# A change to a kernel

A Trainium2 kernel in Tile for eight cores. Each change is traced through the code before it is run; then its result is given, and at the end why.

## The inputs

From the reference program:

~~~python
kernel_name = 'mk_xattn_seq_d2_seqx_r4_2575f5'
~~~

The reference program's inputs, by name, type and shape, before any split over the cores:

~~~text
x: bfloat16 [16, 256, 512]
ctx_2048: bfloat16 [16, 256, 512]
L0_xattn_theta_w: bfloat16 [128, 256]
L0_xattn_theta_b: bfloat16 [128]
L0_xattn_phi_w: bfloat16 [128, 256]
L0_xattn_phi_b: bfloat16 [128]
L0_xattn_g_w: bfloat16 [128, 256]
L0_xattn_g_b: bfloat16 [128]
L0_xattn_w_w: bfloat16 [256, 128]
L0_xattn_w_b: bfloat16 [256]
L0_xattn_bn_gamma: bfloat16 [256]
L0_xattn_bn_beta: bfloat16 [256]
L0_xattn_bn_mean: bfloat16 [256]
L0_xattn_bn_var: bfloat16 [256]
L1_xattn_Wq: bfloat16 [32, 256]
L1_xattn_bq: bfloat16 [32]
L1_xattn_Wk: bfloat16 [32, 256]
L1_xattn_bk: bfloat16 [32]
L1_xattn_Wv: bfloat16 [256, 256]
L1_xattn_bv: bfloat16 [256]
~~~

## The kernel

This version passes the check below.

~~~python
import concourse.bass as bass
import concourse.tile as tile
from concourse import mybir
from concourse import replica_groups as rg
from concourse.masks import make_identity
BF = mybir.dt.bfloat16
F32 = mybir.dt.float32
ALU = mybir.AluOpType
ACTF = mybir.ActivationFunctionType
AX = mybir.AxisListType
ET = mybir.EngineType
NB = 2
C = 256
N = 512
EPS = 1e-5
def input_shard_spec():
    s = (("core_a", "core_b", "hbm"), None, None)
    return {"x": s, "ctx_2048": s}
def kernel(tc, ins, outs):
    nc = tc.nc
    out = outs[0]
    psum_space = bass.MemoryType.PSUM
    with (
        tc.tile_pool(name="const", bufs=1) as cp,
        tc.tile_pool(name="ps", bufs=8, space=psum_space) as pp,
        tc.manual_schedule(engines={ET.PE, ET.DVE, ET.Activation, ET.SP, ET.Pool}),
    ):
        def bank(shape, dt=F32):
            return pp.tile(shape, dt, name="bank", tag="bank")
        c2 = [cp.tile([128, 2, N], BF, name=f"c2_{b}") for b in range(NB)]
        xt = [cp.tile([128, 2, N], BF, name=f"xt_{b}") for b in range(NB)]
        xb = [cp.tile([128, 2, N], F32, name=f"xb_{b}") for b in range(NB)]
        phi_n = cp.tile([128, C], BF, name="phi_n")
        g_n = cp.tile([128, C], BF, name="g_n")
        th_n = cp.tile([128, C], BF, name="th_n")
        wv_n = cp.tile([128, 2, C], BF, name="wv_n")
        ww_n = cp.tile([128, 2, 128], BF, name="ww_n")
        wq_n = cp.tile([32, C], BF, name="wq_n")
        wk_n = cp.tile([128, C], BF, name="wk_n")
        pgb = cp.tile([128, 2, 128], BF, name="pgb")
        vc = cp.tile([128, 16], BF, name="vc")
        ident = cp.tile([128, 128], BF, name="ident")
        junk = cp.tile([128, 512], BF, name="junk")
        rx = [[cp.tile([128, 7, 2, 256], BF, name=f"rx_{b}_{h}") for h in range(2)] for b in range(NB)]
        V_TH, V_BQ, V_BK, V_VAR, V_GAM, V_BET, V_MEAN, V_WB, V_BV = 0, 1, 2, 3, 5, 7, 9, 11, 13
        ctx, x = ins["ctx_2048"], ins["x"]
        def big(src, b):
            return src[b, :, :].rearrange("(t p) n -> p t n", p=128)
        def col(eng, where, nm):
            eng.dma_start(out=vc[:, where:where + 2], in_=ins[nm][:].rearrange("(t p) -> p t", p=128))
        nc.vector.memset(junk[:], 0.0)
        warm_act = cp.tile([128, 8], F32, name="warm_act")
        nc.sync.dma_start(out=phi_n[:], in_=ins["L0_xattn_phi_w"][:, :])
        nc.scalar.dma_start(out=g_n[:], in_=ins["L0_xattn_g_w"][:, :])
        nc.sync.dma_start(out=c2[0][:], in_=big(ctx, 0))
        nc.scalar.dma_start(out=wk_n[:], in_=ins["L1_xattn_Wk"][:, :].partition_broadcast(4))
        nc.scalar.activation(out=warm_act[:], in_=junk[:, 0:8], func=ACTF.Exp)
        nc.sync.dma_start(out=ww_n[:], in_=ins["L0_xattn_w_w"][:, :].rearrange("(t p) c -> p t c", p=128))
        nc.sync.dma_start(out=xt[0][:], in_=big(x, 0))
        nc.sync.dma_start(out=wq_n[:], in_=ins["L1_xattn_Wq"][:, :])
        nc.sync.dma_start(out=th_n[:], in_=ins["L0_xattn_theta_w"][:, :])
        nc.sync.dma_start(out=wv_n[:], in_=ins["L1_xattn_Wv"][:, :].rearrange("(t p) c -> p t c", p=128))
        nc.sync.dma_start(out=c2[1][:], in_=big(ctx, 1))
        nc.sync.dma_start(out=xt[1][:], in_=big(x, 1))
        make_identity(nc, ident[:])
        col(nc.gpsimd, V_VAR, "L0_xattn_bn_var")
        col(nc.gpsimd, V_GAM, "L0_xattn_bn_gamma")
        nc.gpsimd.dma_start(out=pgb[:, 0, :], in_=ins["L0_xattn_phi_b"][:].partition_broadcast(128))
        nc.gpsimd.dma_start(out=pgb[:, 1, :], in_=ins["L0_xattn_g_b"][:].partition_broadcast(128))
        nc.gpsimd.dma_start(out=vc[:, V_TH:V_TH + 1], in_=ins["L0_xattn_theta_b"][:].unsqueeze(1))
        for r in range(4):
            nc.gpsimd.dma_start(out=vc[32 * r:32 * r + 32, V_BK:V_BK + 1], in_=ins["L1_xattn_bk"][:].unsqueeze(1))
        for r in range(4):
            nc.gpsimd.dma_start(out=vc[32 * r:32 * r + 32, V_BQ:V_BQ + 1], in_=ins["L1_xattn_bq"][:].unsqueeze(1))
        col(nc.gpsimd, V_WB, "L0_xattn_w_b")
        col(nc.gpsimd, V_MEAN, "L0_xattn_bn_mean")
        col(nc.gpsimd, V_BET, "L0_xattn_bn_beta")
        col(nc.gpsimd, V_BV, "L1_xattn_bv")
        wj = bank([128, 512])
        for _ in range(7):
            nc.tensor.matmul(wj[:], lhsT=junk[:, 0:128], rhs=junk[:], start=True, stop=True)
        wpg = cp.tile([128, 2, 256], BF, name="wpg")
        wvT = cp.tile([128, 2, 256], BF, name="wvT")
        wthT = cp.tile([128, 2, 128], BF, name="wthT")
        wqT = cp.tile([128, 2, 32], BF, name="wqT")
        wkT = cp.tile([128, 2, 128], BF, name="wkT")
        wsT = cp.tile([128, 256], BF, name="wsT")
        Z = cp.tile([128, 32], BF, name="Z")
        ws_n = cp.tile([128, 2, 128], BF, name="ws_n")
        s_ = cp.tile([128, 2], F32, name="s_")
        mhalf = cp.tile([128, 2], F32, name="mhalf")
        vpe = cp.tile([128, 2], F32, name="vpe")
        cvec = cp.tile([128, 2], F32, name="cvec")
        cvb = cp.tile([128, 2], BF, name="cvb")
        fb = cp.tile([128, 2], F32, name="fb")
        bq2 = cp.tile([128, 1], F32, name="bq2")
        CS = [slice(0, 128), slice(128, 256)]
        def tposes(pairs):
            t = bank([128, len(pairs), 128], BF)
            for i, src in enumerate(pairs):
                k = src.shape[0]
                nc.tensor.transpose(t[:, i, 0:k], src, ident[0:k, 0:k])
            return t
        t_pg = tposes([phi_n[:, CS[0]], g_n[:, CS[0]], phi_n[:, CS[1]], g_n[:, CS[1]]])
        nc.vector.tensor_copy(out=wpg[:].rearrange("p a b -> p (a b)"), in_=t_pg[:].rearrange("p a b -> p (a b)"))
        t_k = tposes([wk_n[:, CS[0]], wk_n[:, CS[1]]])
        nc.scalar.copy(out=wkT[:], in_=t_k[:])
        nc.gpsimd.memset(mhalf[:], -0.5)
        nc.gpsimd.tensor_scalar(vpe[:], vc[:, V_VAR:V_VAR + 2], EPS, None, op0=ALU.add)
        nc.gpsimd.tensor_tensor(out=s_[:], in0=vpe[:], in1=mhalf[:], op=ALU.pow)
        nc.gpsimd.tensor_tensor(out=s_[:], in0=s_[:], in1=vc[:, V_GAM:V_GAM + 2], op=ALU.mult)
        nc.gpsimd.tensor_tensor(out=cvec[:], in0=vc[:, V_WB:V_WB + 2], in1=vc[:, V_MEAN:V_MEAN + 2], op=ALU.subtract)
        nc.gpsimd.tensor_tensor(out=cvec[:], in0=cvec[:], in1=s_[:], op=ALU.mult)
        nc.gpsimd.tensor_tensor(out=cvec[:], in0=cvec[:], in1=vc[:, V_BET:V_BET + 2], op=ALU.add)
        nc.gpsimd.tensor_copy(out=cvb[:], in_=cvec[:])
        nc.gpsimd.tensor_tensor(out=fb[:], in0=cvec[:], in1=vc[:, V_BV:V_BV + 2], op=ALU.add)
        for b in range(NB):
            for cc in range(2):
                nc.gpsimd.tensor_scalar(xb[b][:, cc, :], xt[b][:, cc, :], fb[:, cc:cc + 1], None, op0=ALU.add)
        def per_batch(shape, dt, name):
            return [cp.tile(shape, dt, name=f"{name}_{b}") for b in range(NB)]
        pgT = per_batch([128, 4, 256], BF, "pgT")
        vT = per_batch([128, 4, 256], BF, "vT")
        kr = per_batch([128, N], BF, "kr")
        th = per_batch([128, N], BF, "th")
        MT = per_batch([128, 128], BF, "MT")
        QA = per_batch([128, 32], BF, "QA")
        A = per_batch([128, 256], BF, "A")
        qp = per_batch([128, 128], BF, "qp")
        E = per_batch([128, 4, N], BF, "E")
        ETt = per_batch([128, 4, N], BF, "ET")
        o = [[cp.tile([128, 2, 256], BF, name=f"o_{b}_{h}") for h in range(2)] for b in range(NB)]
        nmax = [[cp.tile([128, 1], F32, name=f"nm_{b}_{i}") for i in range(4)] for b in range(NB)]
        ssum = [[cp.tile([128, 1], F32, name=f"ss_{b}_{i}") for i in range(4)] for b in range(NB)]
        rs = [[cp.tile([128, 1], F32, name=f"rs_{b}_{i}") for i in range(4)] for b in range(NB)]
        st = {}
        def pe_pg(b, mp):
            ps = bank([128, 2, 256])
            for mi in range(2):
                m = mp * 2 + mi
                for cc in range(2):
                    nc.tensor.matmul(ps[:, mi, :], lhsT=c2[b][:, cc, m * 128:(m + 1) * 128],
                                     rhs=wpg[:, cc, :], start=cc == 0, stop=cc == 1)
            nc.vector.tensor_tensor(
                out=pgT[b][:, mp * 2:mp * 2 + 2, :], in0=ps[:],
                in1=pgb[:].rearrange("p a b -> p (a b)").unsqueeze(1).to_broadcast([128, 2, 256]), op=ALU.add)
        def pe_v(b, mp):
            ps = bank([128, 2, 256])
            for mi in range(2):
                m = mp * 2 + mi
                for cc in range(2):
                    nc.tensor.matmul(ps[:, mi, :], lhsT=c2[b][:, cc, m * 128:(m + 1) * 128],
                                     rhs=wvT[:, cc, :], start=cc == 0, stop=cc == 1)
            nc.scalar.copy(out=vT[b][:, mp * 2:mp * 2 + 2, :], in_=ps[:])
        def pe_k(b):
            ps = bank([128, N])
            for cc in range(2):
                nc.tensor.matmul(ps[:], lhsT=wkT[:, cc, :], rhs=c2[b][:, cc, :], start=cc == 0, stop=cc == 1)
            nc.scalar.activation(out=kr[b][:], in_=ps[:], func=ACTF.Identity, bias=vc[:, V_BK:V_BK + 1])
        def pe_th(b):
            ps = bank([128, N])
            for cc in range(2):
                nc.tensor.matmul(ps[:], lhsT=wthT[:, cc, :], rhs=xt[b][:, cc, :], start=cc == 0, stop=cc == 1)
            nc.scalar.activation(out=th[b][:], in_=ps[:], func=ACTF.Identity, bias=vc[:, V_TH:V_TH + 1])
        def pe_M(b):
            ps = bank([128, 128])
            for m in range(4):
                nc.tensor.matmul(ps[:], lhsT=pgT[b][:, m, 128:256], rhs=pgT[b][:, m, 0:128], start=m == 0, stop=m == 3)
            nc.vector.tensor_scalar(MT[b][:], ps[:], 1.0 / N, None, op0=ALU.mult)
        def pe_QA(b):
            ps = bank([128, 32])
            nc.tensor.matmul(ps[:], lhsT=MT[b][:], rhs=Z[:], start=True, stop=True)
            nc.vector.tensor_copy(out=QA[b][:], in_=ps[:])
        def pe_A(b):
            ps = bank([128, 256])
            nc.tensor.matmul(ps[:], lhsT=MT[b][:], rhs=wsT[:], start=True, stop=True)
            nc.scalar.copy(out=A[b][:], in_=ps[:])
        def pe_q(b):
            ps = bank([128, 128])
            for i in range(4):
                for cc in range(2):
                    nc.tensor.matmul(ps[32 * i:32 * i + 32, :], lhsT=wqT[:, cc, :], rhs=xt[b][:, cc, i * 128:(i + 1) * 128],
                                     start=cc == 0, stop=False, tile_position=(0, 32 * i))
            for i in range(4):
                nc.tensor.matmul(ps[32 * i:32 * i + 32, :], lhsT=QA[b][:], rhs=th[b][:, i * 128:(i + 1) * 128],
                                 start=False, stop=True, tile_position=(0, 32 * i))
            nc.vector.tensor_scalar(qp[b][:], ps[:], bq2[:], None, op0=ALU.add)
        def pe_S(b):
            tiles = []
            for i in range(4):
                ps = bank([128, N])
                r = slice(32 * i, 32 * i + 32)
                nc.tensor.matmul(ps[:], lhsT=qp[b][r, :], rhs=kr[b][r, :], start=True, stop=True, tile_position=(32 * i, 0))
                tiles.append(ps)
            st["S", b] = tiles
        def smax(b, i):
            ps = st["S", b][i]
            nc.vector.tensor_reduce(out=nmax[b][i][:], in_=ps[:], axis=AX.X, op=ALU.max, negate=True)
            nc.scalar.activation(out=E[b][:, i, :], in_=ps[:], func=ACTF.Exp, bias=nmax[b][i][:], accum_out=ssum[b][i][:])
        def norm(b, i):
            nc.vector.reciprocal(out=rs[b][i][:], in_=ssum[b][i][:])
            nc.vector.tensor_scalar(E[b][:, i, :], E[b][:, i, :], rs[b][i][:], None, op0=ALU.mult)
            ps = bank([128, 4, 128], BF)
            for j in range(4):
                nc.tensor.transpose(ps[:, j, :], E[b][:, i, j * 128:(j + 1) * 128], ident[:])
            st["T", b, i] = ps
        def evT(b, i, eng):
            cp_ = nc.vector.tensor_copy if eng == "v" else nc.scalar.copy
            cp_(out=ETt[b][:, :, i * 128:(i + 1) * 128], in_=st["T", b, i][:])
        def pe_wy(b, h):
            ps = bank([128, 2, 256])
            st["O", b, h] = ps
            for cc in range(2):
                nc.tensor.matmul(ps[:, cc, :], lhsT=A[b][:, CS[cc]], rhs=th[b][:, h * 256:(h + 1) * 256],
                                 start=cc == 0, stop=False, skip_group_check=True)
        def pe_av(b, i):
            h, ii = divmod(i, 2)
            ps = st["O", b, h]
            for cc in range(2):
                for j in range(4):
                    nc.tensor.matmul(ps[:, cc, ii * 128:(ii + 1) * 128], lhsT=vT[b][:, j, CS[cc]],
                                     rhs=ETt[b][:, j, i * 128:(i + 1) * 128], start=False, stop=j == 3, skip_group_check=True)
        def final(b, h):
            nc.vector.tensor_tensor(out=o[b][h][:], in0=st["O", b, h][:], in1=xb[b][:, :, h * 256:(h + 1) * 256], op=ALU.add)
        pe_pg(0, 0)
        pe_pg(0, 1)
        pe_k(0)
        t_q = tposes([wq_n[:, CS[0]], wq_n[:, CS[1]]])
        nc.scalar.copy(out=wqT[:], in_=t_q[:, :, 0:32])
        t_th = tposes([th_n[:, CS[0]], th_n[:, CS[1]]])
        nc.scalar.copy(out=wthT[:], in_=t_th[:])
        for t in range(2):
            nc.vector.tensor_scalar(ws_n[:, t, :], ww_n[:, t, :], s_[:, t:t + 1], None, op0=ALU.mult)
        pz = bank([128, 32])
        for t in range(2):
            nc.tensor.matmul(pz[:], lhsT=ws_n[:, t, :], rhs=wqT[:, t, :], start=t == 0, stop=t == 1)
        nc.vector.tensor_copy(out=Z[:], in_=pz[:])
        pe_M(0)
        pe_th(0)
        pe_QA(0)
        pbq = bank([128, 1])
        for r in range(4):
            for t in range(2):
                nc.tensor.matmul(pbq[32 * r:32 * r + 32, :], lhsT=wqT[:, t, :], rhs=cvb[:, t:t + 1], start=t == 0, stop=t == 1,
                                 tile_position=(0, 32 * r))
        nc.vector.tensor_scalar(bq2[:], pbq[:], vc[:, V_BQ:V_BQ + 1], None, op0=ALU.add)
        t_w = tposes([ws_n[:, 0, :], ws_n[:, 1, :]])
        nc.scalar.copy(out=wsT[:], in_=t_w[:].rearrange("p a b -> p (a b)"))
        t_v = tposes([wv_n[:, 0, CS[0]], wv_n[:, 1, CS[0]], wv_n[:, 0, CS[1]], wv_n[:, 1, CS[1]]])
        nc.scalar.copy(out=wvT[:].rearrange("p a b -> p (a b)"), in_=t_v[:].rearrange("p a b -> p (a b)"))
        pe_q(0)
        pe_S(0)
        smax(0, 0)
        smax(0, 1)
        pe_v(0, 0)
        smax(0, 2)
        pe_v(0, 1)
        pe_A(0)
        norm(0, 0)
        smax(0, 3)
        evT(0, 0, "v")
        pe_pg(1, 0)
        norm(0, 1)
        pe_wy(0, 0)
        pe_av(0, 0)
        evT(0, 1, "v")
        pe_pg(1, 1)
        norm(0, 2)
        pe_av(0, 1)
        evT(0, 2, "v")
        final(0, 0)
        norm(0, 3)
        pe_wy(0, 1)
        pe_av(0, 2)
        pe_k(1)
        evT(0, 3, "v")
        pe_M(1)
        pe_th(1)
        pe_av(0, 3)
        pe_QA(1)
        final(0, 1)
        pe_A(1)
        pe_q(1)
        pe_S(1)
        smax(1, 0)
        pe_v(1, 0)
        smax(1, 1)
        pe_v(1, 1)
        smax(1, 2)
        norm(1, 0)
        smax(1, 3)
        evT(1, 0, "v")
        norm(1, 1)
        pe_wy(1, 0)
        pe_av(1, 0)
        evT(1, 1, "v")
        norm(1, 2)
        pe_av(1, 1)
        evT(1, 2, "v")
        final(1, 0)
        norm(1, 3)
        pe_wy(1, 1)
        pe_av(1, 2)
        evT(1, 3, "v")
        pe_av(1, 3)
        final(1, 1)
        outv = out[:, :, :].rearrange("(r b) (t p) n -> p b r t n", b=NB, p=128)
        pieces = [(b, h) for b in range(NB) for h in range(2)]
        with tc.collective(replica_groups=[list(range(8))], shared_outs=[rx[b][h][:] for b, h in pieces], sems=8) as cl:
            for arm in tc.SwitchCoreId(engines=[ET.Pool, ET.SP], n=128):
                rank = arm.logical % 8
                base = arm.logical - rank
                if rank == 0:
                    cl.wait_entry_barrier(synchronizes=[rx[b][h][:] for b, h in pieces])
                    for pi, (b, h) in enumerate(pieces):
                        ns = slice(h * 256, (h + 1) * 256)
                        nc.sync.dma_start(out=outv[:, b, 0, :, ns], in_=o[b][h][:])
                        for grp, (lo, hi) in enumerate(((1, 4), (4, 8))):
                            inc = sum(rg.get_cc_xor_peer_info(base + r, r).peer_dma_mask.bit_count() for r in range(lo, hi))
                            cl.wait_inc(cl.sems[pi * 2 + grp], inc, acquire=[rx[b][h][:, lo - 1:hi - 1, :, :]])
                            for t in range(2):
                                nc.sync.dma_start(out=outv[:, b, lo:hi, t, ns], in_=rx[b][h][:, lo - 1:hi - 1, t, :])
                else:
                    info = rg.get_cc_xor_peer_info(arm.logical, rank)
                    for pi, (b, h) in enumerate(pieces):
                        cl.remote_dma(rx[b][h][:, rank - 1, :, :], o[b][h][:], remote_sem=cl.sems[pi * 2 + (0 if rank < 4 else 1)],
                                      pid=info.peer_pid, routing_id=info.peer_routing_id, dma_engine_mask=info.peer_dma_mask)
~~~

## The check

Each version is built for the chip and then run in the instruction-level simulator with its race detector on. The run must end, and the outputs must be finite and agree with the reference within bounds. A version can fail by a data race, a semaphore race, a deadlock, NaN or inf, wrong values, a read of memory that it has not written, or a refusal by the build. The simulator fills memory that was never written with NaN and refuses most reads of bytes that still belong to an earlier tile. Tile gives a tile its slot at its first write; tiles of one tag take their slots in the order in which the code first writes them, while other ready work may be reordered; a deadlock over slots is found when the kernel is built.

## Change 1, to the kernel above

~~~diff
--- before.py
+++ after.py
@@ -22,14 +22,15 @@
     psum_space = bass.MemoryType.PSUM
     with (
         tc.tile_pool(name="const", bufs=1) as cp,
-        tc.tile_pool(name="ps", bufs=8, space=psum_space) as pp,
+        tc.tile_pool(name="ps", bufs=7, space=psum_space) as pp,
+        tc.tile_pool(name="po", bufs=1, space=psum_space) as ppo,
         tc.manual_schedule(engines={ET.PE, ET.DVE, ET.Activation, ET.SP, ET.Pool}),
     ):
         def bank(shape, dt=F32):
             return pp.tile(shape, dt, name="bank", tag="bank")
         c2 = [cp.tile([128, 2, N], BF, name=f"c2_{b}") for b in range(NB)]
+        xb = [cp.tile([128, 2, N], F32, name=f"xb_{b}") for b in range(NB)]
         xt = [cp.tile([128, 2, N], BF, name=f"xt_{b}") for b in range(NB)]
-        xb = [cp.tile([128, 2, N], F32, name=f"xb_{b}") for b in range(NB)]
         phi_n = cp.tile([128, C], BF, name="phi_n")
         g_n = cp.tile([128, C], BF, name="g_n")
         th_n = cp.tile([128, C], BF, name="th_n")
@@ -55,35 +56,32 @@
         nc.sync.dma_start(out=c2[0][:], in_=big(ctx, 0))
         nc.scalar.dma_start(out=wk_n[:], in_=ins["L1_xattn_Wk"][:, :].partition_broadcast(4))
         nc.scalar.activation(out=warm_act[:], in_=junk[:, 0:8], func=ACTF.Exp)
-        nc.sync.dma_start(out=ww_n[:], in_=ins["L0_xattn_w_w"][:, :].rearrange("(t p) c -> p t c", p=128))
-        nc.sync.dma_start(out=xt[0][:], in_=big(x, 0))
+        for where, nm in ((V_WB, "L0_xattn_w_b"), (V_MEAN, "L0_xattn_bn_mean"), (V_BET, "L0_xattn_bn_beta")):
+            col(nc.scalar, where, nm)
         nc.sync.dma_start(out=wq_n[:], in_=ins["L1_xattn_Wq"][:, :])
         nc.sync.dma_start(out=th_n[:], in_=ins["L0_xattn_theta_w"][:, :])
+        nc.sync.dma_start(out=xt[0][:], in_=big(x, 0))
+        nc.sync.dma_start(out=ww_n[:], in_=ins["L0_xattn_w_w"][:, :].rearrange("(t p) c -> p t c", p=128))
         nc.sync.dma_start(out=wv_n[:], in_=ins["L1_xattn_Wv"][:, :].rearrange("(t p) c -> p t c", p=128))
         nc.sync.dma_start(out=c2[1][:], in_=big(ctx, 1))
         nc.sync.dma_start(out=xt[1][:], in_=big(x, 1))
         make_identity(nc, ident[:])
         col(nc.gpsimd, V_VAR, "L0_xattn_bn_var")
-        col(nc.gpsimd, V_GAM, "L0_xattn_bn_gamma")
         nc.gpsimd.dma_start(out=pgb[:, 0, :], in_=ins["L0_xattn_phi_b"][:].partition_broadcast(128))
         nc.gpsimd.dma_start(out=pgb[:, 1, :], in_=ins["L0_xattn_g_b"][:].partition_broadcast(128))
+        col(nc.gpsimd, V_GAM, "L0_xattn_bn_gamma")
+        nc.gpsimd.dma_start(out=vc[:, V_BK:V_BK + 1], in_=ins["L1_xattn_bk"][:].unsqueeze(1).partition_broadcast(4))
         nc.gpsimd.dma_start(out=vc[:, V_TH:V_TH + 1], in_=ins["L0_xattn_theta_b"][:].unsqueeze(1))
-        for r in range(4):
-            nc.gpsimd.dma_start(out=vc[32 * r:32 * r + 32, V_BK:V_BK + 1], in_=ins["L1_xattn_bk"][:].unsqueeze(1))
-        for r in range(4):
-            nc.gpsimd.dma_start(out=vc[32 * r:32 * r + 32, V_BQ:V_BQ + 1], in_=ins["L1_xattn_bq"][:].unsqueeze(1))
-        col(nc.gpsimd, V_WB, "L0_xattn_w_b")
-        col(nc.gpsimd, V_MEAN, "L0_xattn_bn_mean")
-        col(nc.gpsimd, V_BET, "L0_xattn_bn_beta")
-        col(nc.gpsimd, V_BV, "L1_xattn_bv")
+        nc.gpsimd.dma_start(out=vc[:, V_BQ:V_BQ + 1], in_=ins["L1_xattn_bq"][:].unsqueeze(1).partition_broadcast(4))
         wj = bank([128, 512])
         for _ in range(7):
             nc.tensor.matmul(wj[:], lhsT=junk[:, 0:128], rhs=junk[:], start=True, stop=True)
         wpg = cp.tile([128, 2, 256], BF, name="wpg")
         wvT = cp.tile([128, 2, 256], BF, name="wvT")
-        wthT = cp.tile([128, 2, 128], BF, name="wthT")
-        wqT = cp.tile([128, 2, 32], BF, name="wqT")
-        wkT = cp.tile([128, 2, 128], BF, name="wkT")
+        wx = cp.tile([128, 576], BF, name="wx")
+        wkT = wx[:, 0:256].rearrange("p (a b) -> p a b", a=2)
+        wthT = wx[:, 256:512].rearrange("p (a b) -> p a b", a=2)
+        wqT = wx[:, 512:576].rearrange("p (a b) -> p a b", a=2)
         wsT = cp.tile([128, 256], BF, name="wsT")
         Z = cp.tile([128, 32], BF, name="Z")
         ws_n = cp.tile([128, 2, 128], BF, name="ws_n")
@@ -103,20 +101,26 @@
             return t
         t_pg = tposes([phi_n[:, CS[0]], g_n[:, CS[0]], phi_n[:, CS[1]], g_n[:, CS[1]]])
         nc.vector.tensor_copy(out=wpg[:].rearrange("p a b -> p (a b)"), in_=t_pg[:].rearrange("p a b -> p (a b)"))
-        t_k = tposes([wk_n[:, CS[0]], wk_n[:, CS[1]]])
-        nc.scalar.copy(out=wkT[:], in_=t_k[:])
+        t_x = bank([128, 576], BF)
+        for cc in range(2):
+            nc.tensor.transpose(t_x[:, cc * 128:cc * 128 + 128], wk_n[:, CS[cc]], ident[:])
+        for cc in range(2):
+            nc.tensor.transpose(t_x[:, 256 + cc * 128:384 + cc * 128], th_n[:, CS[cc]], ident[:])
+        for cc in range(2):
+            nc.tensor.transpose(t_x[:, 512 + cc * 32:544 + cc * 32], wq_n[:, CS[cc]], ident[0:32, 0:32])
+        nc.vector.tensor_copy(out=wx[:], in_=t_x[:])
         nc.gpsimd.memset(mhalf[:], -0.5)
         nc.gpsimd.tensor_scalar(vpe[:], vc[:, V_VAR:V_VAR + 2], EPS, None, op0=ALU.add)
         nc.gpsimd.tensor_tensor(out=s_[:], in0=vpe[:], in1=mhalf[:], op=ALU.pow)
         nc.gpsimd.tensor_tensor(out=s_[:], in0=s_[:], in1=vc[:, V_GAM:V_GAM + 2], op=ALU.mult)
+        for t in range(2):
+            nc.gpsimd.tensor_scalar(ws_n[:, t, :], ww_n[:, t, :], s_[:, t:t + 1], None, op0=ALU.mult)
+        col(nc.gpsimd, V_BV, "L1_xattn_bv")
         nc.gpsimd.tensor_tensor(out=cvec[:], in0=vc[:, V_WB:V_WB + 2], in1=vc[:, V_MEAN:V_MEAN + 2], op=ALU.subtract)
         nc.gpsimd.tensor_tensor(out=cvec[:], in0=cvec[:], in1=s_[:], op=ALU.mult)
         nc.gpsimd.tensor_tensor(out=cvec[:], in0=cvec[:], in1=vc[:, V_BET:V_BET + 2], op=ALU.add)
         nc.gpsimd.tensor_copy(out=cvb[:], in_=cvec[:])
         nc.gpsimd.tensor_tensor(out=fb[:], in0=cvec[:], in1=vc[:, V_BV:V_BV + 2], op=ALU.add)
-        for b in range(NB):
-            for cc in range(2):
-                nc.gpsimd.tensor_scalar(xb[b][:, cc, :], xt[b][:, cc, :], fb[:, cc:cc + 1], None, op0=ALU.add)
         def per_batch(shape, dt, name):
             return [cp.tile(shape, dt, name=f"{name}_{b}") for b in range(NB)]
         pgT = per_batch([128, 4, 256], BF, "pgT")
@@ -133,17 +137,26 @@
         nmax = [[cp.tile([128, 1], F32, name=f"nm_{b}_{i}") for i in range(4)] for b in range(NB)]
         ssum = [[cp.tile([128, 1], F32, name=f"ss_{b}_{i}") for i in range(4)] for b in range(NB)]
         rs = [[cp.tile([128, 1], F32, name=f"rs_{b}_{i}") for i in range(4)] for b in range(NB)]
+        dg = [[cp.tile([128, 128], BF, name=f"dg_{b}_{i}") for i in range(4)] for b in range(NB)]
         st = {}
+        def alloc(*keys):
+            for k in keys:
+                st[k] = bank([128, N])
+        def pg_mm(ps, b, m):
+            for cc in range(2):
+                nc.tensor.matmul(ps, lhsT=c2[b][:, cc, m * 128:(m + 1) * 128], rhs=wpg[:, cc, :], start=cc == 0, stop=cc == 1)
         def pe_pg(b, mp):
-            ps = bank([128, 2, 256])
             for mi in range(2):
-                m = mp * 2 + mi
-                for cc in range(2):
-                    nc.tensor.matmul(ps[:, mi, :], lhsT=c2[b][:, cc, m * 128:(m + 1) * 128],
-                                     rhs=wpg[:, cc, :], start=cc == 0, stop=cc == 1)
+                pg_mm(st["pg", b, mp][:, mi * 256:mi * 256 + 256], b, mp * 2 + mi)
+        def ev_pg(b, mp):
             nc.vector.tensor_tensor(
-                out=pgT[b][:, mp * 2:mp * 2 + 2, :], in0=ps[:],
+                out=pgT[b][:, mp * 2:mp * 2 + 2, :], in0=st["pg", b, mp][:].rearrange("p (a b) -> p a b", a=2),
                 in1=pgb[:].rearrange("p a b -> p (a b)").unsqueeze(1).to_broadcast([128, 2, 256]), op=ALU.add)
+        def pg_fine(b):
+            for m in range(4):
+                ps = bank([128, 256])
+                pg_mm(ps[:], b, m)
+                nc.vector.tensor_tensor(out=pgT[b][:, m, :], in0=ps[:], in1=pgb[:].rearrange("p a b -> p (a b)"), op=ALU.add)
         def pe_v(b, mp):
             ps = bank([128, 2, 256])
             for mi in range(2):
@@ -163,52 +176,52 @@
                 nc.tensor.matmul(ps[:], lhsT=wthT[:, cc, :], rhs=xt[b][:, cc, :], start=cc == 0, stop=cc == 1)
             nc.scalar.activation(out=th[b][:], in_=ps[:], func=ACTF.Identity, bias=vc[:, V_TH:V_TH + 1])
         def pe_M(b):
-            ps = bank([128, 128])
+            ps = bank([128, 160])
+            st["M", b] = ps
             for m in range(4):
-                nc.tensor.matmul(ps[:], lhsT=pgT[b][:, m, 128:256], rhs=pgT[b][:, m, 0:128], start=m == 0, stop=m == 3)
-            nc.vector.tensor_scalar(MT[b][:], ps[:], 1.0 / N, None, op0=ALU.mult)
+                nc.tensor.matmul(ps[:, 0:128], lhsT=pgT[b][:, m, 128:256], rhs=pgT[b][:, m, 0:128], start=m == 0, stop=m == 3)
+            nc.vector.tensor_scalar(MT[b][:], ps[:, 0:128], 1.0 / N, None, op0=ALU.mult)
         def pe_QA(b):
-            ps = bank([128, 32])
-            nc.tensor.matmul(ps[:], lhsT=MT[b][:], rhs=Z[:], start=True, stop=True)
-            nc.vector.tensor_copy(out=QA[b][:], in_=ps[:])
+            ps = st["M", b]
+            nc.tensor.matmul(ps[:, 128:160], lhsT=MT[b][:], rhs=Z[:], start=True, stop=True)
+            nc.vector.tensor_copy(out=QA[b][:], in_=ps[:, 128:160])
         def pe_A(b):
             ps = bank([128, 256])
             nc.tensor.matmul(ps[:], lhsT=MT[b][:], rhs=wsT[:], start=True, stop=True)
             nc.scalar.copy(out=A[b][:], in_=ps[:])
-        def pe_q(b):
+        def pe_qx(b):
             ps = bank([128, 128])
             for i in range(4):
                 for cc in range(2):
                     nc.tensor.matmul(ps[32 * i:32 * i + 32, :], lhsT=wqT[:, cc, :], rhs=xt[b][:, cc, i * 128:(i + 1) * 128],
                                      start=cc == 0, stop=False, tile_position=(0, 32 * i))
+            st["q", b] = ps
+        def pe_q(b):
+            ps = st["q", b]
             for i in range(4):
                 nc.tensor.matmul(ps[32 * i:32 * i + 32, :], lhsT=QA[b][:], rhs=th[b][:, i * 128:(i + 1) * 128],
                                  start=False, stop=True, tile_position=(0, 32 * i))
             nc.vector.tensor_scalar(qp[b][:], ps[:], bq2[:], None, op0=ALU.add)
         def pe_S(b):
-            tiles = []
             for i in range(4):
-                ps = bank([128, N])
                 r = slice(32 * i, 32 * i + 32)
-                nc.tensor.matmul(ps[:], lhsT=qp[b][r, :], rhs=kr[b][r, :], start=True, stop=True, tile_position=(32 * i, 0))
-                tiles.append(ps)
-            st["S", b] = tiles
+                nc.tensor.matmul(st["S", b, i][:], lhsT=qp[b][r, :], rhs=kr[b][r, :], start=True, stop=True, tile_position=(32 * i, 0))
         def smax(b, i):
-            ps = st["S", b][i]
+            ps = st["S", b, i]
             nc.vector.tensor_reduce(out=nmax[b][i][:], in_=ps[:], axis=AX.X, op=ALU.max, negate=True)
             nc.scalar.activation(out=E[b][:, i, :], in_=ps[:], func=ACTF.Exp, bias=nmax[b][i][:], accum_out=ssum[b][i][:])
         def norm(b, i):
-            nc.vector.reciprocal(out=rs[b][i][:], in_=ssum[b][i][:])
-            nc.vector.tensor_scalar(E[b][:, i, :], E[b][:, i, :], rs[b][i][:], None, op0=ALU.mult)
-            ps = bank([128, 4, 128], BF)
+            nc.gpsimd.tensor_tensor(out=dg[b][i][:], in0=ident[:], in1=ssum[b][i][:].to_broadcast([128, 128]), op=ALU.divide)
+        def pe_T(b, i):
+            ps = bank([128, 4, 128])
             for j in range(4):
-                nc.tensor.transpose(ps[:, j, :], E[b][:, i, j * 128:(j + 1) * 128], ident[:])
+                nc.tensor.matmul(ps[:, j, :], lhsT=E[b][:, i, j * 128:(j + 1) * 128], rhs=dg[b][i][:], start=True, stop=True)
             st["T", b, i] = ps
         def evT(b, i, eng):
             cp_ = nc.vector.tensor_copy if eng == "v" else nc.scalar.copy
             cp_(out=ETt[b][:, :, i * 128:(i + 1) * 128], in_=st["T", b, i][:])
         def pe_wy(b, h):
-            ps = bank([128, 2, 256])
+            ps = ppo.tile([128, 2, 256], F32, name="po", tag="po")
             st["O", b, h] = ps
             for cc in range(2):
                 nc.tensor.matmul(ps[:, cc, :], lhsT=A[b][:, CS[cc]], rhs=th[b][:, h * 256:(h + 1) * 256],
@@ -222,106 +235,128 @@
                                      rhs=ETt[b][:, j, i * 128:(i + 1) * 128], start=False, stop=j == 3, skip_group_check=True)
         def final(b, h):
             nc.vector.tensor_tensor(out=o[b][h][:], in0=st["O", b, h][:], in1=xb[b][:, :, h * 256:(h + 1) * 256], op=ALU.add)
-        pe_pg(0, 0)
-        pe_pg(0, 1)
-        pe_k(0)
-        t_q = tposes([wq_n[:, CS[0]], wq_n[:, CS[1]]])
-        nc.scalar.copy(out=wqT[:], in_=t_q[:, :, 0:32])
-        t_th = tposes([th_n[:, CS[0]], th_n[:, CS[1]]])
-        nc.scalar.copy(out=wthT[:], in_=t_th[:])
-        for t in range(2):
-            nc.vector.tensor_scalar(ws_n[:, t, :], ww_n[:, t, :], s_[:, t:t + 1], None, op0=ALU.mult)
-        pz = bank([128, 32])
-        for t in range(2):
-            nc.tensor.matmul(pz[:], lhsT=ws_n[:, t, :], rhs=wqT[:, t, :], start=t == 0, stop=t == 1)
-        nc.vector.tensor_copy(out=Z[:], in_=pz[:])
-        pe_M(0)
-        pe_th(0)
-        pe_QA(0)
-        pbq = bank([128, 1])
-        for r in range(4):
-            for t in range(2):
-                nc.tensor.matmul(pbq[32 * r:32 * r + 32, :], lhsT=wqT[:, t, :], rhs=cvb[:, t:t + 1], start=t == 0, stop=t == 1,
-                                 tile_position=(0, 32 * r))
-        nc.vector.tensor_scalar(bq2[:], pbq[:], vc[:, V_BQ:V_BQ + 1], None, op0=ALU.add)
-        t_w = tposes([ws_n[:, 0, :], ws_n[:, 1, :]])
-        nc.scalar.copy(out=wsT[:], in_=t_w[:].rearrange("p a b -> p (a b)"))
-        t_v = tposes([wv_n[:, 0, CS[0]], wv_n[:, 1, CS[0]], wv_n[:, 0, CS[1]], wv_n[:, 1, CS[1]]])
-        nc.scalar.copy(out=wvT[:].rearrange("p a b -> p (a b)"), in_=t_v[:].rearrange("p a b -> p (a b)"))
-        pe_q(0)
-        pe_S(0)
-        smax(0, 0)
-        smax(0, 1)
-        pe_v(0, 0)
-        smax(0, 2)
-        pe_v(0, 1)
-        pe_A(0)
-        norm(0, 0)
-        smax(0, 3)
-        evT(0, 0, "v")
-        pe_pg(1, 0)
-        norm(0, 1)
-        pe_wy(0, 0)
-        pe_av(0, 0)
-        evT(0, 1, "v")
-        pe_pg(1, 1)
-        norm(0, 2)
-        pe_av(0, 1)
-        evT(0, 2, "v")
-        final(0, 0)
-        norm(0, 3)
-        pe_wy(0, 1)
-        pe_av(0, 2)
-        pe_k(1)
-        evT(0, 3, "v")
-        pe_M(1)
-        pe_th(1)
-        pe_av(0, 3)
-        pe_QA(1)
-        final(0, 1)
-        pe_A(1)
-        pe_q(1)
-        pe_S(1)
-        smax(1, 0)
-        pe_v(1, 0)
-        smax(1, 1)
-        pe_v(1, 1)
-        smax(1, 2)
-        norm(1, 0)
-        smax(1, 3)
-        evT(1, 0, "v")
-        norm(1, 1)
-        pe_wy(1, 0)
-        pe_av(1, 0)
-        evT(1, 1, "v")
-        norm(1, 2)
-        pe_av(1, 1)
-        evT(1, 2, "v")
-        final(1, 0)
-        norm(1, 3)
-        pe_wy(1, 1)
-        pe_av(1, 2)
-        evT(1, 3, "v")
-        pe_av(1, 3)
-        final(1, 1)
+        def mk_xb(b, h):
+            for cc in range(2):
+                nc.gpsimd.tensor_scalar(xb[b][:, cc, h * 256:(h + 1) * 256], xt[b][:, cc, h * 256:(h + 1) * 256],
+                                        fb[:, cc:cc + 1], None, op0=ALU.add)
         outv = out[:, :, :].rearrange("(r b) (t p) n -> p b r t n", b=NB, p=128)
         pieces = [(b, h) for b in range(NB) for h in range(2)]
-        with tc.collective(replica_groups=[list(range(8))], shared_outs=[rx[b][h][:] for b, h in pieces], sems=8) as cl:
+        first = [True]
+        def ship(b, h):
+            pi = b * 2 + h
+            ns = slice(h * 256, (h + 1) * 256)
             for arm in tc.SwitchCoreId(engines=[ET.Pool, ET.SP], n=128):
                 rank = arm.logical % 8
                 base = arm.logical - rank
                 if rank == 0:
-                    cl.wait_entry_barrier(synchronizes=[rx[b][h][:] for b, h in pieces])
-                    for pi, (b, h) in enumerate(pieces):
-                        ns = slice(h * 256, (h + 1) * 256)
-                        nc.sync.dma_start(out=outv[:, b, 0, :, ns], in_=o[b][h][:])
-                        for grp, (lo, hi) in enumerate(((1, 4), (4, 8))):
-                            inc = sum(rg.get_cc_xor_peer_info(base + r, r).peer_dma_mask.bit_count() for r in range(lo, hi))
-                            cl.wait_inc(cl.sems[pi * 2 + grp], inc, acquire=[rx[b][h][:, lo - 1:hi - 1, :, :]])
-                            for t in range(2):
-                                nc.sync.dma_start(out=outv[:, b, lo:hi, t, ns], in_=rx[b][h][:, lo - 1:hi - 1, t, :])
+                    if first[0]:
+                        cl.wait_entry_barrier(synchronizes=[rx[b][h][:] for b, h in pieces])
+                    nc.sync.dma_start(out=outv[:, b, 0, :, ns], in_=o[b][h][:])
+                    for grp, (lo, hi) in enumerate(((1, 4), (4, 8))):
+                        inc = sum(rg.get_cc_xor_peer_info(base + r, r).peer_dma_mask.bit_count() for r in range(lo, hi))
+                        cl.wait_inc(cl.sems[pi * 2 + grp], inc, acquire=[rx[b][h][:, lo - 1:hi - 1, :, :]])
+                        for t in range(2):
+                            nc.sync.dma_start(out=outv[:, b, lo:hi, t, ns], in_=rx[b][h][:, lo - 1:hi - 1, t, :])
                 else:
                     info = rg.get_cc_xor_peer_info(arm.logical, rank)
-                    for pi, (b, h) in enumerate(pieces):
-                        cl.remote_dma(rx[b][h][:, rank - 1, :, :], o[b][h][:], remote_sem=cl.sems[pi * 2 + (0 if rank < 4 else 1)],
-                                      pid=info.peer_pid, routing_id=info.peer_routing_id, dma_engine_mask=info.peer_dma_mask)
+                    cl.remote_dma(rx[b][h][:, rank - 1, :, :], o[b][h][:], remote_sem=cl.sems[pi * 2 + (0 if rank < 4 else 1)],
+                                  pid=info.peer_pid, routing_id=info.peer_routing_id, dma_engine_mask=info.peer_dma_mask)
+            first[0] = False
+        with tc.collective(replica_groups=[list(range(8))], shared_outs=[rx[b][h][:] for b, h in pieces], sems=8) as cl:
+            pg_fine(0)
+            pe_k(0)
+            pe_th(0)
+            t_v = tposes([wv_n[:, 0, CS[0]], wv_n[:, 1, CS[0]], wv_n[:, 0, CS[1]], wv_n[:, 1, CS[1]]])
+            nc.vector.tensor_copy(out=wvT[:].rearrange("p a b -> p (a b)"), in_=t_v[:].rearrange("p a b -> p (a b)"))
+            pe_M(0)
+            pz = bank([128, 32])
+            for t in range(2):
+                nc.tensor.matmul(pz[:], lhsT=ws_n[:, t, :], rhs=wqT[:, t, :], start=t == 0, stop=t == 1)
+            nc.scalar.copy(out=Z[:], in_=pz[:])
+            pe_qx(0)
+            pe_v(0, 0)
+            pe_QA(0)
+            pbq = bank([128, 1])
+            for r in range(4):
+                for t in range(2):
+                    nc.tensor.matmul(pbq[32 * r:32 * r + 32, :], lhsT=wqT[:, t, :], rhs=cvb[:, t:t + 1], start=t == 0, stop=t == 1,
+                                     tile_position=(0, 32 * r))
+            nc.vector.tensor_scalar(bq2[:], pbq[:], vc[:, V_BQ:V_BQ + 1], None, op0=ALU.add)
+            t_w = tposes([ws_n[:, 0, :], ws_n[:, 1, :]])
+            nc.scalar.copy(out=wsT[:], in_=t_w[:].rearrange("p a b -> p (a b)"))
+            pe_q(0)
+            pe_v(0, 1)
+            pe_A(0)
+            alloc(("S", 0, 0), ("S", 0, 1), ("pg", 1, 0), ("pg", 1, 1), ("S", 0, 2), ("S", 0, 3))
+            pe_S(0)
+            mk_xb(0, 0)
+            smax(0, 0)
+            smax(0, 1)
+            pe_pg(1, 0)
+            ev_pg(1, 0)
+            pe_pg(1, 1)
+            pe_wy(0, 0)
+            norm(0, 0)
+            pe_T(0, 0)
+            evT(0, 0, "s")
+            norm(0, 1)
+            pe_k(1)
+            smax(0, 2)
+            ev_pg(1, 1)
+            pe_T(0, 1)
+            pe_av(0, 0)
+            evT(0, 1, "s")
+            mk_xb(0, 1)
+            smax(0, 3)
+            pe_M(1)
+            pe_th(1)
+            norm(0, 2)
+            pe_av(0, 1)
+            pe_T(0, 2)
+            pe_QA(1)
+            evT(0, 2, "s")
+            final(0, 0)
+            norm(0, 3)
+            pe_qx(1)
+            pe_T(0, 3)
+            pe_q(1)
+            evT(0, 3, "v")
+            alloc(("S", 1, 0), ("S", 1, 1), ("S", 1, 2), ("S", 1, 3))
+            pe_wy(0, 1)
+            pe_av(0, 2)
+            pe_S(1)
+            ship(0, 0)
+            smax(1, 0)
+            pe_av(0, 3)
+            smax(1, 1)
+            mk_xb(1, 0)
+            final(0, 1)
+            pe_v(1, 0)
+            pe_A(1)
+            norm(1, 0)
+            pe_T(1, 0)
+            smax(1, 2)
+            pe_v(1, 1)
+            evT(1, 0, "v")
+            norm(1, 1)
+            pe_T(1, 1)
+            ship(0, 1)
+            pe_wy(1, 0)
+            pe_av(1, 0)
+            smax(1, 3)
+            evT(1, 1, "s")
+            mk_xb(1, 1)
+            norm(1, 2)
+            pe_T(1, 2)
+            pe_av(1, 1)
+            evT(1, 2, "s")
+            norm(1, 3)
+            pe_T(1, 3)
+            final(1, 0)
+            ship(1, 0)
+            pe_wy(1, 1)
+            pe_av(1, 2)
+            evT(1, 3, "v")
+            pe_av(1, 3)
+            final(1, 1)
+            ship(1, 1)
~~~

### Trace

1. The diff by hunk.
 - Pools: "ps" drops to 7 bufs; new pool "po" has 1. `xb` and `xt` swap definition order.
 - Input DMAs: `V_WB`, `V_MEAN`, `V_BET` go to the ACT queue; sync loads are reordered; `V_BK` and `V_BQ` become one broadcast DMA each; `V_BV` moves later.
 - `wkT`, `wthT`, `wqT` become views of `wx`, filled through one bank `t_x` and one copy.
 - Pool: `ws_n` is made there; the `xb` loop becomes `mk_xb(b, h)`.
 - Helpers: new `dg`, `alloc`, `pg_fine`, `ev_pg`, `pe_qx`, `pe_T`; QA shares M's bank in columns 128:160; normalization moves into a matmul.
 - Schedule: compute moves inside `tc.collective`; shipping is four calls of `ship`, with the barrier under `first[0]`.

2. Space. Seven "ps" banks plus one "po" bank make eight, the whole of PSUM. `t_x` is 576 × 2 = 1152 bytes and fits a bank. M is 160 × 4 = 640 bytes. `pe_T` is 4 × 128 × 4 = 2048 bytes, exactly one bank. SBUF gains only `dg` (8 × 256 bytes per partition), which is small.

3. Vector constants. ACT's `col` calls write vc[:,11:13], [:,9:11], [:,7:9]; these are still the names `cvec` reads. `V_BK` (column 2) and `V_BQ` (column 1) take `[32,1]` broadcast by 4: 4 × 32 × 1 = 128 elements into 128 partitions, in order r, then p, as the removed loops did. Could the shape be refused? The kept `wk_n` load uses the same 2-D `partition_broadcast(4)` into 128 partitions, and the element counts agree here too. The Trainium skill does not state the builder's shape check, so a small doubt remains. `V_BV` is written before `fb` reads columns 13:15.

4. `wx`. Transposes write 0:128, 128:256 (wk), 256:384, 384:512 (th), 512:544, 544:576 (wq). All runs are even and start on 4-byte boundaries. For wq, the [32,128] input with `ident[0:32, 0:32]` gives 128 × 32. So all 576 columns exist before `nc.vector.tensor_copy(out=wx[:], in_=t_x[:])`. The views split as a=2 with widths 128, 128 and 32, matching the matmul uses. PSUM page of the Trainium skill: a 2-byte transpose overwrites and clears the bank's bits; nothing accumulates in this bank.

5. Pool arithmetic. `ws_n` reads `ww_n` (sync DMA) and `s_` after its gamma multiply; the readers are `pz` and `t_w`, both later. `dg` divides `ident` by `ssum` broadcast along the free dimension. All are SBUF operands, so Pool's lack of PSUM access is respected. Off-diagonal entries are 0/ssum = 0; `ssum` is at least about 1 because the row maximum contributes exp(0). No NaN arises.

6. Does `pe_T` give the same matrix? lhsT is E[q, m] with K = q, rhs is dg[q, q']; the output is E[q', m]/ssum[q'], the normalized transpose. Four `start=True, stop=True` groups share the bank, but each is complete before the next clears bits. Data survive, since `first_mm` clears only bits. Rounding of 1/ssum to bf16 is a relative error of about 2^-9, comparable to the old rounding of E.

7. M and QA share a bank. `pe_QA` needs MT, which DVE makes by reading columns 0:128, so the PE write to 128:160 follows that read through data. M's group is complete when QA's start clears the bits. QA's reader waits for the matmul. No overlap remains.

8. `pe_qx` leaves four groups open, each in its own quadrant of a private bank. Between it and `pe_q(0)` come v(0,0), QA, pbq and t_w, all in other banks. `pe_q` adds with `start=False` to set bits. For batch 1, `pe_T(0, 3)` intervenes in its own bank. The partial sums are kept.

9. Slots over "ps", counting tiles whose last access is still ahead in code. The start: `wj`, `t_pg`, `t_x` and four `pg_fine` tiles fill seven; the eighth, `pe_k(0)`, waits for an earlier release whose accessors are already in the code. Around `pe_qx(0)` only M and q stay open. `alloc` names six tiles, but only first writes take slots: S00, S01, S02, S03 at `pe_S(0)`. At `pe_pg(1, 0)`, S02 and S03 remain plus pg10, so 3. Then pg11: 3. `pe_T(0, 0)`: 4, drained by `evT`. `pe_k(1)`: 4. After `smax(0, 2)`, `ev_pg(1, 1)` and `smax(0, 3)` none of these is left. M1, th1 and T02: 3. q1 and T03: 2. `pe_S(1)` needs 4; with v10, A1 and T10 each drained in turn the count stays under 7. No tile needs a release that lies later in code.

10. "po" has one slot. Writes and final reads run wy(0,0), av 0, av 1, `final(0, 0)`; then wy(0,1) after it; `final(0, 1)` comes before wy(1,0); `final(1, 0)` before wy(1,1). Each new owner follows the last reader. `cc == 0` starts, clearing the bank; cc=1 finds bits clear and overwrites; av adds.

11. Read-before-write in the new order. vT(0) is filled by v00 and v01 before av(0,0); vT(1) before av(1,0). A(0), A(1) precede their wy. `evT(b, i)` precedes `pe_av(b, i)` for all eight: for example evT(0,1), then av(0,1); evT(1,3), then av(1,3). Every norm follows its smax; norm(1,2) comes after smax(1,2), listed earlier. `mk_xb(0, 0)`, (0,1), (1,0), (1,1) each precede the matching `final`. kr1, th1 and QA1 precede `pe_q(1)` and `pe_S(1)`. `bq2` precedes both q reads.

12. Shipping. `first[0]` turns False after the arm loop, so every rank-0 arm gets the barrier in the first `ship`. Semaphores are pi*2+grp, 0 to 7, each used by one piece and group, as before, with unchanged increments. Comprehension variables do not leak into `ship`'s `b, h`. Could the early ship block compute? On other cores Pool waits for `o`, written by a `final` earlier in code; on rank 0 SP waits for peers, and all of SP's input loads were issued earlier. Peers need nothing of rank 0 beyond entry. No cycle appears. `remote_dma` reads `o`, which is never rewritten.

13. Weighing: the riskiest new accesses are the second use of M's bank, closed by `lhsT=MT[b][:]`, and the mid-kernel `ship`, closed by the distinct `cl.sems[pi * 2 + ...]` and the finals placed before it. Residual doubt sits with unseen builder checks on the Pool divide and on repeated core switches within one collective. The forecast is a pass.

Verdict before the run: it passes the check (chance of passing: 80 in 100).

### Result

The version was refused by the build.

~~~text
AssertionError: tensor_tensor on nc.gpsimd: divide with in0 dt.bfloat16, in1 dt.float32 and out dt.bfloat16 has no Pool-engine datapath: with a floating-point out the Pool engine runs only pow, or add, subtract and mult on floating-point inputs (neuron-cc: NCC_IBIR766 "the Pool engine only supports pow/add/subtract/mult for float TensorTensor", or NCC_IXCG966 / NCC_IXCG083 when in0 is a 32- or 64-bit integer); use nc.vector.tensor_tensor
~~~

## Trying a fix

The message refuses a `tensor_tensor` on `nc.gpsimd`: `divide` with in0 bfloat16, in1 float32 and out bfloat16. Only the line in `norm` fits: in0 is `ident`, in1 is the broadcast `ssum`, out is `dg`. With a floating-point output Pool runs pow, add, subtract and mult, not divide, so the operation itself is at fault. Change 1 set this off when it replaced the DVE reciprocal and scaling of `E`. A repair has to give `dg` the diagonal 1/`ssum` without a Pool divide. The unused `rs` tiles can hold a DVE reciprocal, and Pool can multiply `ident` by it in the `tensor_scalar` form already used for `ws_n`; the diagonal stays on Pool. The other printed Pool `tensor_tensor` calls use pow, mult, subtract or add, so none repeats the slip.

~~~diff
--- before.py
+++ after.py
@@ -212,5 +212,6 @@
             nc.scalar.activation(out=E[b][:, i, :], in_=ps[:], func=ACTF.Exp, bias=nmax[b][i][:], accum_out=ssum[b][i][:])
         def norm(b, i):
-            nc.gpsimd.tensor_tensor(out=dg[b][i][:], in0=ident[:], in1=ssum[b][i][:].to_broadcast([128, 128]), op=ALU.divide)
+            nc.vector.reciprocal(out=rs[b][i][:], in_=ssum[b][i][:])
+            nc.gpsimd.tensor_scalar(dg[b][i][:], ident[:], rs[b][i][:], None, op0=ALU.mult)
         def pe_T(b, i):
             ps = bank([128, 4, 128])
~~~

The divide is gone: DVE takes the reciprocal as the starting kernel did, and Pool multiplies a bf16 tile by an fp32 per-partition scalar, as for `ws_n`. No tile is added. The reciprocal makes DVE wait for ACT's `accum_out`, whose `smax` stands earlier in code each time, so no cycle forms. The remaining risk is a fault hidden behind the refusal, in the repeated core switches or the two broadcast bias loads. A pass is likelier. Chance of passing: 77 in 100.

The patched version passed the check.

The patched version passed the simulator check and was not run on a chip. The patch cures the fault: the quotient is now taken by an operation that the build accepts, and `dg` still normalizes inside `pe_T`. It gives up a part of the move to Pool, since each `norm` call again puts a small reciprocal on DVE between `accum_out` and the Pool multiply. The fault lies in that one line of `norm`; the message itself names another way to replace it, `nc.vector.tensor_tensor`, which was not tried.

## Why change 1 failed

The deciding rule comes from the build's message: a Pool `tensor_tensor` with a floating-point output has a short list of legal operations, and division is not among them, whatever the shapes or the schedule. Before the change `norm` took the reciprocal and scaled `E` on `nc.vector`, with its transposes on `nc.tensor`, and Pool was never asked for a division.

On a chip. The build refuses this version, so no program exists and nothing reaches a chip.

The trace in hindsight. Step 5 went wrong. It recorded that "`dg` divides `ident` by `ssum`" and went on with "All are SBUF operands, so Pool's lack of PSUM access is respected". It tested memory space and the value of 0/`ssum`, but never whether Pool has a floating-point divide. Step 13 only listed "unseen builder checks on the Pool divide" as leftover doubt.

The printed code gave a warning, not the rule: `ALU.divide` is new to the kernel, and the removed lines took the quotient with `nc.vector.reciprocal`. Step 13's other named doubt, repeated core switches within one collective, did not come true: the patched version keeps them and passed.

A smaller correction. Step 9 counts "M1, th1 and T02: 3", but th1's bank is last read inside `pe_th(1)`, so by the step's own criterion 2 are open; the conclusion is unaffected.

To carry over. When a change moves elementwise arithmetic to `nc.gpsimd`, check the operation itself against the dtypes, besides the memory space: a Pool `tensor_tensor` with a floating-point output is limited to pow, or add, subtract and mult on floating-point inputs. An `ALU` operation that no earlier Pool line uses deserves that check first.
